# A change to a kernel

A Trainium2 kernel in raw Bass. Each change is traced through the code before it is run; then its result is given, and at the end why.

## The inputs

From the reference program:

~~~python
kernel_name = 'mk_xattn_ffn_d1_seqx_r4_ae4b90'
~~~

The reference program's inputs, by name, type and shape:

~~~text
x: float32 [4, 512, 512]
ctx_512: float32 [4, 512, 128]
L0_xattn_W0: float32 [8, 128, 64]
L0_xattn_a_self0: float32 [8, 64]
L0_xattn_a_neigh0: float32 [8, 64]
L0_xattn_b0: float32 [8, 64]
L0_xattn_W1: float32 [8, 512, 64]
L0_xattn_a_self1: float32 [8, 64]
L0_xattn_a_neigh1: float32 [8, 64]
L0_xattn_b1: float32 [8, 64]
L0_ffn_W1: float32 [2048, 512]
L0_ffn_W2: float32 [512, 2048]
~~~

## The kernel

This version passes the check below. Parts that the changes do not touch are left out, as marked.

~~~python
import concourse.bass as bass
from concourse import mybir
from contextlib import ExitStack
FP32 = mybir.dt.float32
FP16 = mybir.dt.float16
BF16 = mybir.dt.bfloat16
ALU = mybir.AluOpType
ACT = mybir.ActivationFunctionType
AX = mybir.AxisListType
P = 128
G, N, F_IN = 4, 512, 128
H, F_OUT = 8, 64
D = H * F_OUT
FF = 2048
RT = N // P
NT = G * RT
KD = D // P
KF = FF // P
FC = FF // D
HK = KF // 2
# ... lines 21 to 25 left out
ROUND16 = 1536.0
class Chain:
    def __init__(self, eng, sem, base=0):
        self.eng, self.sem, self.base, self.n = eng, sem, base, 0
# ... lines 30 to 32 left out
    def add(self, ins):
        self.n += 1
        ins.then_inc(self.sem, 1)
def general_attention(nc, A, x2, ident, sb, pb, sem):
# ... lines 37 to 40 left out
    hT = sb("gp_hT", [P, KD, N], FP32)
    W = [sb("gp_gat_w0", [P, 1, D], FP32), sb("gp_gat_w1", [P, KD, D], FP32)]
# ... lines 43 to 69 left out
    const_in, x_in, t_out, t_in = sem("g_const_in"), sem("g_x_in"), sem("g_t_out"), sem("g_t_in")
    chain, v_ready, var_ready, rstd_ready, mask_ready = (sem(s) for s in (
        "g_chain", "g_v_ready", "g_var_ready", "g_rstd_ready", "g_mask_ready"))
# ... lines 73 to 80 left out
    with nc.Block() as block:
# ... lines 82 to 106 left out
        def _(pe):
# ... lines 108 to 110 left out
            with pe.Fori(0, G) as g:
                pe.wait_ge(x_in, 32 * g + 32)
                for l in range(2):
                    XT = ctxT if l == 0 else hT
# ... lines 115 to 274 left out
def feed_forward(nc, A, x2, wq, wdeq, ident16, sb, pb, sem):
# ... lines 276 to 292 left out
    hid = sb("gp_hidden", [P, 2, FF], FP32)
    ham = sb("gp_h_absmax", [P, 2, 4], FP32)
# ... lines 295 to 298 left out
    ps_1 = [pb(f"gp_ps_1_{i}", [P, D], FP32) for i in range(2)]
    ps_h = [pb(f"gp_ps_h_{i}", [P, HK * P], FP16) for i in range(2)]
    ps_2 = pb("gp_ps_2", [P, D], FP32)
    half_set, chain, xvar, xrstd, xq, xdq_ready = (sem(s) for s in (
        "f_half_set", "f_chain", "f_xvar", "f_xrstd", "f_xq", "f_xdq"))
    xT, xqT_ready, f1, silu, hq, hT, hqT_a, hqT_b, f2, outr = (sem(s) for s in (
        "f_xT", "f_xqT", "f_f1", "f_silu", "f_hq", "f_hT", "f_hqT_a", "f_hqT_b", "f_f2", "f_out"))
    stored = [sem(f"f_stored{i}") for i in range(2)]
    with nc.Block() as block:
# ... lines 308 to 323 left out
        def _(pe):
# ... lines 325 to 336 left out
            def hidden(n, j, first=False):
                pe.wait_ge(xqT_ready, n + 1)
                for c in range(FC):
                    if not (first and c < 2):
                        pe.wait_ge(silu, FC * n + c - 1)
                    for kc in range(KD):
                        last = nc.tensor.matmul(ps_1[c % 2][:], xqT[:, j, kc, :], w1q[:, kc, c * D:(c + 1) * D],
                                                start=(kc == 0), stop=(kc == KD - 1))
                    last.then_inc(f1, 1)
            def project(n, j, first=False):
# ... lines 347 to 349 left out
                for c in range(HK):
                    last = nc.tensor.transpose(ps_h[0][:, c * P:(c + 1) * P], h16[:, j, c * P:(c + 1) * P], ident16[:])
# ... lines 352 to 354 left out
                for c in range(HK):
                    last = nc.tensor.transpose(ps_h[1][:, c * P:(c + 1) * P],
# ... lines 357 to 361 left out
                for kc in range(KF):
                    if kc == HK:
                        pe.wait_ge(hqT_b, n + 1)
                    last = nc.tensor.matmul(ps_2[:], hqT[:, j, kc, :], w2q[:, kc, :],
# ... lines 366 to 388 left out
        def _(act):
# ... lines 390 to 404 left out
            def copy_hT(n, j):
                act.wait_ge(hT, 2 * n + 1)
                if not (isinstance(n, int) and n < 2):
                    act.wait_ge(f2, n - 1)
                nc.scalar.activation(hqT[:, j, 0:HK].rearrange("p c n -> p (c n)"), ps_h[0][:], ACT.Copy,
                                     bias=-ROUND16).then_inc(hqT_a, 1)
# ... lines 411 to 431 left out
        def _(dve):
            def dequant_x():
                nc.vector.tensor_scalar(xdq[:], xan[:], wdeq[:, 0:1], None, ALU.mult).then_inc(xdq_ready, 1)
            PER_X, PER_T = RT * 4 + 1 + 4, 4
            def prepare_x(g, link):
# ... lines 437 to 449 left out
                for t in range(RT):
                    link.add(nc.vector.tensor_reduce(xam[:, t:t + 1], xc[:, t, :], AX.X, ALU.max,
                                                     apply_absolute_value=True))
# ... lines 453 to 461 left out
                for t in range(RT):
                    qv = q16[:, g % 2, t, :] if isinstance(g, int) else \
                        q16[:, bass.ds(g % 2, 1), t, :].rearrange("p o d -> p (o d)")
                    last = nc.vector.tensor_scalar(qv, xc[:, t, :], xA[:, t:t + 1], ROUND16, ALU.mult, ALU.add)
                last.then_inc(xq, 1)
            def round_h(n, j, link, first=False):
                dve.wait_ge(silu, FC * (n + 1))
                link(nc.vector.tensor_reduce(ham[:, j, 0:1], hid[:, j, :], AX.X, ALU.max, apply_absolute_value=True))
                link(nc.vector.tensor_scalar(ham[:, j, 1:2], ham[:, j, 0:1], QMIN_SCALE, 1.0 / QMAX, ALU.max, ALU.mult))
                link(nc.vector.reciprocal(ham[:, j, 2:3], ham[:, j, 1:2]))
                link(nc.vector.tensor_scalar(ham[:, j, 3:4], ham[:, j, 1:2], wdeq[:, 1:2], None, ALU.mult))
                if not first:
                    dve.wait_ge(hT, 2 * (n - 1))
                nc.vector.tensor_scalar(h16[:, j, :], hid[:, j, :], ham[:, j, 2:3], ROUND16,
                                        ALU.mult, ALU.add).then_inc(hq, 1)
            def copy_hT(n, j, first=False):
                dve.wait_ge(hT, 2 * n + 2)
                if not first:
                    dve.wait_ge(f2, n - 1)
                nc.vector.tensor_scalar(hqT[:, j, HK:KF].rearrange("p c n -> p (c n)"), ps_h[1][:], -ROUND16, None,
                                        ALU.add).then_inc(hqT_b, 1)
            def result(n, j, first=False):
                dve.wait_ge(f2, n + 1)
                if not first:
                    dve.wait_ge(stored[j], 8 * (n - j))
                xv = x2[:, n, :] if isinstance(n, int) else x2[:, bass.ds(n, 1), :].rearrange("p o d -> p (o d)")
                nc.vector.scalar_tensor_tensor(out=res[:, j, :], in0=ps_2[:], scalar=ham[:, j, 3:4], in1=xv,
                                               op0=ALU.mult, op1=ALU.add).then_inc(outr, 1)
# ... lines 490 to 501 left out
            per_g, base = RT * PER_T + PER_X, link.n
# ... lines 503 to 521 left out
def wait(eng, sem, value):
    if not isinstance(value, int) or value > 0:
        eng.wait_ge(sem, value)
# ... lines 525 to 528 left out
def one_neighbour(nc, A, wq, wdeq, ident, ident16, verdict, sb, pb, sem):
    NS = 6
    PC = FF
    X = sb("x_all", [P, NT, D], FP32)
    raw = sb("w_raw", [P, NS, PC], FP32)
    slot = [[0, 1, 2, 3], [4, 5, 0, 1]]
    w16 = sb("w_rounded", [P, 2, PC], FP16)
# ... lines 536 to 538 left out
    ones = sb("ones", [P, P], FP32)
    w0 = sb("w0", [P, D], FP32)
    w1 = sb("w1", [P, KD, D], FP32)
    b0T = sb("b0T", [P, KD], FP32)
# ... lines 543 to 547 left out
    idx = sb("idx", [P, NT, 1], mybir.dt.uint32)
    idx2 = sb("idx2", [P, NT, 1], mybir.dt.uint32)
    cg = sb("ctx_gathered", [P, RT, F_IN], FP32)
    yT = sb("yT", [P, N], FP32)
    E = sb("elu_exp", [P, 2, D], FP32)
    hT = sb("hT", [P, KD, N], FP32)
    gb = sb("gat_out", [P, 2, D], FP32)
    junk = sb("squares", [P, D], FP32)
# ... lines 556 to 565 left out
    xdq = sb("x_dequant", [P, 2, 2], FP32)
    nhalf = sb("neg_half", [P, 2], FP32)
    phalf = sb("half", [P, 64], FP32)
    rest = sb("wait_carrier", [P, 1], FP32)
# ... lines 570 to 575 stand in the diff
    b1h = h16[0:96, 0, 0:2 * D].bitcast(BF16).rearrange("p (k d) -> p k d", k=2)
    hqT = sb("hqT", [P, 2, KF, P], BF16)
    res = sb("result", [P, 2, D], FP32)
    norms = sb("norms", [P, 10], FP32)
    rown = sb("ctx_norms", [P, NT], FP32)
# ... lines 581 to 586 stand in the diff
    slack = sb("slack", [P, 1], FP32)
    a_row, b0_row = raw[0:1, 4, :], raw[0:1, 5, 0:D]
    ps_x = pb("ps_x", [P, D], FP16)
    ps_1 = [pb(f"ps_1_{i}", [P, D], FP32) for i in range(2)]
    ps_h = [pb(f"ps_h_{i}", [P, HK * P], FP16) for i in range(2)]
    ps_2 = pb("ps_2", [P, D], FP32)
    ps_g = [pb(f"ps_g{i}", [P, D], FP32) for i in range(2)]
    idx_dram = nc.dram_tensor("idx_scratch", [NT * P, 1], mybir.dt.uint32)
    idx_v = idx_dram.ap().rearrange("(g p t) o -> p g (t o)", g=G, t=RT)
    ctx_rows = A["ctx"].rearrange("g n f -> (g n) f")
    x_v = A["x"].rearrange("g (p t) d -> p g (t d)", t=RT)
    out_v = A["out"].rearrange("g (p t) d -> p g (t d)", t=RT)
    ff_v = [A["ff1"].rearrange("(c p) f -> p c f", p=P), A["ff2"].rearrange("(c p) d -> p c d", p=P)]
# ... lines 600 to 616 stand in the diff
            def load_x(g):
                sp.dma_start(X[:, g * RT:(g + 1) * RT, :].rearrange("p t d -> p (t d)"), x_v[:, g, :]).then_inc(x_in[g], 16)
            def load_piece(i, c):
                dst, src = raw[:, slot[i][c], :], ff_v[i]
                n = KD if i == 0 else KF
                src = src[:, c * n // KD:(c + 1) * n // KD, :].rearrange("p c f -> p (c f)") if i == 0 else \
                    src[:, c * n // KD:(c + 1) * n // KD, :]
                if i:
                    dst = dst.rearrange("p (c f) -> p c f", f=D)
                sp.dma_start(dst, src).then_inc(ff_in[i][c], 16)
            load_x(0)
            sp.dma_start(w0[:], A["w0"]).then_inc(w0_in, 16)
# ... lines 629 to 644 stand in the diff
            sp.wait_ge(rounded, KD + 2)
            sp.dma_start(a_row, A["a_flat"]).then_inc(row_in, 16)
            sp.dma_start(b0_row, A["b0row"]).then_inc(row_in, 16)
            with sp.Fori(0, G) as g:
                for t in range(RT):
                    j = t % 2
                    sp.wait_ge(outr, RT * g + t + 1)
                    sp.dma_start(out_v[:, bass.ds(g, 1), t * D:(t + 1) * D], res[:, j:j + 1, :]).then_inc(stored[j], 16)
            for j in range(2):
                sp.wait_ge(stored[j], 16 * (NT // 2))
        @block.gpsimd
        def _(pool):
            for n, i in enumerate((ident, ident16)):
                nc.gpsimd.memset(i[:], 0.0).then_inc(id_set, 1)
                pool.wait_ge(id_set, 2 * n + 1)
# ... lines 660 to 681 stand in the diff
            def add_x(n, j):
                pool.wait_ge(g1_done, n + 1)
                x = at(X, n)
                nc.gpsimd.tensor_tensor(x, x, gb[:, j, :], ALU.add).then_inc(x2_done, 1)
            def root(m):
                pool.wait_ge(xvar, m + 1)
                nc.gpsimd.tensor_tensor(xrs[:], xve[:], nhalf[:], ALU.pow).then_inc(xrstd, 1)
            second_places(0)
# ... lines 690 to 705 stand in the diff
            nc.gpsimd.tensor_tensor(rms[:], rms[:], phalf[:, 0:NT], ALU.pow).then_inc(pow2_out, 1)
        @block.tensor
        def _(pe):
# ... lines 709 to 725 stand in the diff
                    if t == 0:
                        pe.wait_ge(h0_done, KD * (g + 1))
                    if t >= 2:
                        pe.wait_ge(g1_done, RT * g + t - 1)
                    ps = ps_g[(t + 1) % 2]
                    nc.tensor.matmul(ps[:], sel[:], b1p[:], start=True, stop=False)
                    for c in range(KD):
                        last = nc.tensor.matmul(ps[:], hT[:, c, t * P:(t + 1) * P], w1[:, c, :],
                                                start=False, stop=(c == KD - 1))
                    last.then_inc(g1_mm, 1)
            def transpose_x(n, i):
                if i % 2 == 0:
                    pe.wait_ge(xq, n // 2 + 1 if isinstance(n, int) else (n - i) // 2 + i // 2 + 1)
                wait(pe, xqT_ready, n)
                for c in range(KD):
                    last = nc.tensor.transpose(ps_x[:, c * P:(c + 1) * P],
                                               q16[:, i // 2, i % 2, c * P:(c + 1) * P], ident16[:])
                last.then_inc(xT, 1)
            w1q = wq[0][:].rearrange("p (c f) -> p c f", c=KD)
# ... lines 745 to 750 stand in the diff
                        last = nc.tensor.matmul(ps_1[c % 2][:], xqT[:, j, kc, :], w1q[:, kc, c * D:(c + 1) * D],
                                                start=(kc == 0), stop=(kc == KD - 1))
                    last.then_inc(f1, 1)
            def transpose_h(n, j):
                pe.wait_ge(hq, n + 1)
                for b, copied in enumerate((hqT_a, hqT_b)):
                    wait(pe, copied, n)
                    for c in range(HK):
                        k = b * HK + c
# ... lines 760 to 813 stand in the diff
                act.wait_ge(ff_in[i][c], 16)
                wait(act, asq_done, KD * i + c)
                nc.scalar.activation(hid[:, 1, :], raw[:, slot[i][c], :], ACT.Abs,
                                     accum_out=wsums[:, i, c:c + 1]).then_inc(asq_done, 1)
            def round_piece(i, c):
                n = KD * i + c
# ... lines 820 to 832 stand in the diff
                    nc.scalar.activation(E[:, (t + 1) % 2, :], ps_g[(t + 1) % 2][:], ACT.Exp).then_inc(e1, 1)
            def squares(g):
                act.wait_ge(x_in[g], 16)
                for t in range(RT):
                    n = RT * g + t
                    wait(act, sq_done, n)
                    nc.scalar.activation(junk[:], X[:, n, :], ACT.Square,
                                         accum_out=sumsq[:, n:n + 1]).then_inc(sq_done, 1)
            def copy_xT(n, j):
                act.wait_ge(xT, n + 1)
                wait(act, f1, FC * (n - 1))
                nc.scalar.activation(xqT[:, j].rearrange("p c n -> p (c n)"), ps_x[:], ACT.Copy,
                                     bias=-ROUND16).then_inc(xqT_ready, 1)
            def silus(n, i):
                if i % 2 == 0:
                    act.wait_ge(xdq_ready, (n - i) // 2 + i // 2 + 1)
                wait(act, hq, n - 1)
                for c in range(FC):
                    act.wait_ge(f1, FC * n + c + 1)
                    nc.scalar.activation(hid[:, i % 2, c * D:(c + 1) * D], ps_1[c % 2][:], ACT.Silu,
                                         scale=xdq[:, i // 2, i % 2:i % 2 + 1]).then_inc(silu, 1)
            def copy_hT(n, j):
                act.wait_ge(hTt, 2 * n + 1)
# ... lines 856 to 905 stand in the diff
                link(nc.vector.max(top[:, n, :], X[:, n, :]))
                link(nc.vector.max_index(place[:, n % 2, :], top[:, n, :], X[:, n, :]))
                nc.vector.tensor_scalar(idx[:, n, :], place[:, n % 2, 0:1], float(N - 1), float(n // RT * N),
                                        ALU.min, ALU.add).then_inc(idx_ready, 1)
            def split_b1():
                dve.wait_ge(b_in, 32)
                link(nc.vector.memset(sel[:], 0.0))
                for k in range(3):
                    last = nc.vector.memset(sel[32 * k:32 * k + 1, :], 1.0)
                last.then_inc(sel_set, 1)
# ... lines 916 to 922 left out
            def weight_scale(i):
                dve.wait_ge(asq_done, KD * (i + 1))
                nc.vector.tensor_reduce(wsum[:, i:i + 1], wsums[:, i, :], AX.X, ALU.add).then_inc(summed, 2)
                dve.wait_ge(wtotal, i + 1)
# ... lines 927 to 945 stand in the diff
                    n = RT * g + t
                    k = (t + 1) % 2
                    dve.wait_ge(e1, n + 1)
                    link(nc.vector.tensor_scalar(E[:, k, :], E[:, k, :], 1.0, -1.0, ALU.min, ALU.add))
                    wait(dve, x2_done, n - 1)
                    nc.vector.tensor_tensor(gb[:, t % 2, :], ps_g[k][:], E[:, k, :], ALU.max).then_inc(g1_done, 1)
            def statistics(g, q):
                dve.wait_ge(x2_done, RT * g + 2 * q + 2)
                for t in range(2):
                    link.add(nc.vector.bn_stats(xst[:, t, :], at(X, RT * g + 2 * q + t)))
                dve.wait_ge(chain, link.base + link.n)
# ... lines 957 to 959 left out
                dve.wait_ge(chain, link.base + link.n)
# ... lines 961 to 964 left out
                dve.wait_ge(chain, link.base + link.n)
                link(nc.vector.tensor_reduce(xam[:], xc[:], AX.X, ALU.max, apply_absolute_value=True))
            def round_x(g, q):
                dve.wait_ge(xrstd, 2 * g + q + 1)
                link(nc.vector.tensor_tensor(xan[:], xam[:], xrs[:], ALU.mult))
                link(nc.vector.tensor_scalar(xan[:], xan[:], QMIN_SCALE, 1.0 / QMAX, ALU.max, ALU.mult))
                link(nc.vector.reciprocal(xiv[:], xan[:]))
                link(nc.vector.tensor_tensor(xA[:], xiv[:], xrs[:], ALU.mult))
                wait(dve, silu, FC * (RT * (g - 1) + 2 * q + 2))
                nc.vector.tensor_scalar(xdq[:, q, :], xan[:], wdeq[:, 0:1], None, ALU.mult).then_inc(xdq_ready, 1)
                for t in range(2):
                    last = nc.vector.tensor_scalar(q16[:, q, t, :], xc[:, t, :], xA[:, t:t + 1], ROUND16,
# ... lines 977 to 984 stand in the diff
                wait(dve, hTt, 2 * (n - 1))
                nc.vector.tensor_scalar(h16[:, j, :], hid[:, j, :], ham[:, j, 2:3], ROUND16,
                                        ALU.mult, ALU.add).then_inc(hq, 1)
            def copy_hT(n, j):
                dve.wait_ge(hTt, 2 * n + 2)
                wait(dve, f2, n - 1)
                nc.vector.tensor_scalar(hqT[:, j, HK:KF].rearrange("p c n -> p (c n)"), ps_h[1][:], -ROUND16, None,
                                        ALU.add).then_inc(hqT_b, 1)
            def result(n, j):
                dve.wait_ge(chain, link.base + link.n)
                dve.wait_ge(f2, n + 1)
# ... lines 996 to 1026 stand in the diff
                dve.wait_ge(n_mm, 1)
                link.add(nc.vector.memset(sq0[:, 10:16], 0.0))
                link.add(nc.vector.memset(sq0[:, 48:64], 0.0))
                link.add(nc.vector.tensor_reduce(sq0[:, 0:1], ps_g[1][0:1, 0:P], AX.X, ALU.max))
                link(nc.vector.tensor_copy(sq0[:, 2:10], ps_g[0][0:1, 1:9]))
                link.add(nc.vector.tensor_copy(sq0[:, 10:11], ps_g[0][0:1, 0:1]))
                link(nc.vector.tensor_scalar(rms[:], sumsq[:], 1.0 / N, EPS, ALU.mult, ALU.add))
                dve.sem_inc(pow_in, 1)
                dve.sem_inc(pow2_in, 1)
            def bound_rest():
# ... lines 1037 to 1047 left out
                nc.vector.tensor_scalar(small[:, 8:9], small[:, 6:7], 2.1 / -MASK_VAL, 256.0 / -MASK_VAL,
                                        ALU.mult, ALU.add).then_inc(c_ready, 1)
            def row_slack():
                dve.wait_ge(c_mm, 1)
                dve.wait_ge(pow2_out, 1)
# ... lines 1053 to 1056 left out
                link(nc.vector.scalar_tensor_tensor(out=far[:, 0, :], in0=rms[:], scalar=bnd[:], in1=far[:, 0, :],
                                                    op0=ALU.mult, op1=ALU.add))
                link(nc.vector.tensor_tensor(far[:, 1, :], top[:, :, 0], top[:, :, 1], ALU.subtract))
                link(nc.vector.tensor_tensor(far[:, 1, :], far[:, 1, :], far[:, 0, :], ALU.subtract))
                nc.vector.tensor_reduce(slack[:], far[:, 1, :], AX.X, ALU.min).then_inc(v_in, 1)
            link = Chain(dve, chain)
            link.add(nc.vector.memset(ones[:], 1.0))
            dve.wait_ge(chain, link.n)
            dve.sem_inc(ones_set, 1)
            dve.wait_ge(x_in[0], 16)
# ... lines 1067 to 1107 stand in the diff
        def scope(c):
            return (lambda n, s, d: c.enter_context(nc.sbuf_tensor(n, s, d)),
                    lambda n, s, d: c.enter_context(nc.psum_tensor(n, s, d)),
                    lambda n: c.enter_context(nc.semaphore(n)))
        sb, pb, sem = scope(ctx)
        ident = sb("ident", [P, P], FP32)
        ident16 = sb("ident16", [P, P], FP16)
        verdict = sb("verdict", [1, 1], mybir.dt.int32)
        wq = [sb("w1q", [P, KD * FF], BF16), sb("w2q", [P, KF * D], BF16)]
        wdeq = sb("w_dequant", [P, 2], FP32)
# ... lines 1118 to 1154 left out
~~~

## The check

Each version is built for the chip and then run in the instruction-level simulator with its race detector on. The run must end, and the outputs must be finite and agree with the reference within bounds. A version can fail by a data race, a semaphore race, a deadlock, NaN or inf, wrong values, a read of memory that it has not written, or a refusal by the build. The simulator fills memory that was never written with NaN and refuses most reads of bytes that still belong to an earlier tile.

## Change 1, to the kernel above

~~~diff
--- before.py
+++ after.py
@@ -570,6 +570,7 @@
     q16 = sb("x_rounded", [P, 2, 2, D], FP16)
     xqT = sb("xqT", [P, 2, KD, P], BF16)
     hid = sb("hidden", [P, 2, FF], FP32)
+    hmx = sb("h_chunk_max", [P, FC], FP32)
     ham = sb("h_absmax", [P, 2, 4], FP32)
     h16 = sb("h_rounded", [P, 2, FF], FP16)
     b1r = hid[0:96, 0, 0:2 * D].rearrange("p (k d) -> p k d", k=2)
@@ -581,6 +582,7 @@
     sq0 = sb("squared_row", [1, 64], FP32)
     rt0 = sb("root_row", [1, 64], FP32)
     small = sb("small", [1, 16], FP32)
+    warm = sb("warm", [1, 2], FP32)
     bnd = sb("bound", [P, 1], FP32)
     rms = sb("rms", [P, NT], FP32)
     far = sb("far", [P, 2, NT], FP32)
@@ -600,17 +602,24 @@
     names = ("id_set ones_set sel_set half_set chain summed wtotal scaled rounded clipped wq_done idx_ready "
              "b1_ready yT_mm yT_cp h0_mm e0 h0_done g1_mm e1 g1_done sq_done x2_done xvar xrstd xq xdq_ready "
              "xT xqT_ready f1 silu hq hTt hqT_a hqT_b f2 outr asq_done norm_sq norm_ready n_mm pow_in pow_out "
-             "c_ready c_mm v_in v_mm verdict_ready pow2_in pow2_out").split()
+             "c_ready warmed c_mm v_in v_mm verdict_ready pow2_in pow2_out").split()
     S = {n: sem("s_" + n) for n in names}
     (id_set, ones_set, sel_set, half_set, chain, summed, wtotal, scaled, rounded, clipped, wq_done, idx_ready,
      b1_ready, yT_mm, yT_cp, h0_mm, e0, h0_done, g1_mm, e1, g1_done, sq_done, x2_done, xvar, xrstd, xq, xdq_ready,
      xT, xqT_ready, f1, silu, hq, hTt, hqT_a, hqT_b, f2, outr, asq_done, norm_sq, norm_ready, n_mm, pow_in, pow_out,
-     c_ready, c_mm, v_in, v_mm, verdict_ready, pow2_in, pow2_out) = (S[n] for n in names)
+     c_ready, warmed, c_mm, v_in, v_mm, verdict_ready, pow2_in, pow2_out) = (S[n] for n in names)
     x_in = [sem(f"s_x_in{g}") for g in range(G)]
     ff_in = [[sem(f"s_ff_in{i}_{c}") for c in range(KD)] for i in range(2)]
     w0_in, w1_in, b_in, ctx_in, row_in = (sem(f"s_{n}") for n in ("w0_in", "w1_in", "b_in", "ctx_in", "row_in"))
-    idx_out, idx2_in, cg_in = (sem(f"s_{n}") for n in ("idx_out", "idx2_in", "cg_in"))
+    idx_out, cg_in = [sem("s_idx_out0"), sem("s_idx_out")], sem("s_cg_in")
+    idx2_in = [sem(f"s_idx2_in{t}") for t in range(RT)]
     stored = [sem(f"s_stored{i}") for i in range(2)]
+    def store_places(eng, g):
+        eng.dma_start(idx_v[:, g, :], idx[:, g * RT:(g + 1) * RT, :].rearrange("p t o -> p (t o)")).then_inc(idx_out[min(g, 1)], 16)
+    def first_banks(g):
+        if isinstance(g, int) and g < 2:
+            return ps_1[0], [ps_g[1], ps_1[1], ps_g[0], ps_1[0]]
+        return ps_g[0], [ps_g[1], ps_g[0], ps_g[1], ps_g[0]]
     with nc.Block() as block:
         @block.sync
         def _(sp):
@@ -629,16 +638,20 @@
             sp.dma_start(b0T[:], A["b0T"]).then_inc(b_in, 16)
             sp.dma_start(b1[:], A["b"][1].partition_broadcast(96)).then_inc(b_in, 16)
             load_x(1)
+            sp.wait_ge(x_in[0], 16)
             sp.dma_start(w1[:], A["w1"].rearrange("(c p) d -> p c d", p=P)).then_inc(w1_in, 16)
-            for c in range(KD):
-                load_piece(0, c)
+            sp.wait_ge(w1_in, 16)
             load_x(2)
-            for c in range(2):
-                load_piece(1, c)
+            sp.wait_ge(x_in[2], 16)
             load_x(3)
-            for c in range(2, KD):
-                sp.wait_ge(rounded, c - 1)
-                load_piece(1, c)
+            sp.wait_ge(x_in[3], 16)
+            pieces = [(i, c) for i in range(2) for c in range(KD)]
+            for n, (i, c) in enumerate(pieces):
+                if n >= 2:
+                    sp.wait_ge(ff_in[pieces[n - 2][0]][pieces[n - 2][1]], 16)
+                if (i, c) >= (1, 2):
+                    sp.wait_ge(rounded, c - 1)
+                load_piece(i, c)
             sp.wait_ge(rounded, 3)
             sp.dma_start(raw[:, 2, :].rearrange("p (t f) -> p t f", f=F_IN),
                          A["ctx"].rearrange("g (t p) f -> p (g t) f", p=P)).then_inc(ctx_in, 16)
@@ -660,22 +673,25 @@
                 nc.gpsimd.affine_select(out=i[:], in_=i[:], compare_op=ALU.not_equal, fill=1.0, base=0,
                                         pattern=[[-1, P]], channel_multiplier=1).then_inc(id_set, 1)
             nc.gpsimd.memset(nhalf[:], -0.5)
+            nc.gpsimd.memset(warm[:], 0.0).then_inc(id_set, 1)
             nc.gpsimd.memset(phalf[:], 0.5).then_inc(half_set, 1)
             pool.wait_ge(half_set, 1)
             def second_places(g):
-                pool.wait_ge(idx_ready, RT * (g + 1))
-                pool.dma_start(idx_v[:, g, :], idx[:, g * RT:(g + 1) * RT, :].rearrange("p t o -> p (t o)")
-                               ).then_inc(idx_out, 16)
-                pool.wait_ge(idx_out, 16 * (g + 1))
+                if g:
+                    pool.wait_ge(idx_ready, RT * (g + 1))
+                    store_places(pool, g)
+                    pool.wait_ge(idx_out[1], 16 * g)
+                else:
+                    pool.wait_ge(idx_out[0], 16)
                 for t in range(RT):
                     n = RT * g + t
                     nc.gpsimd.indirect_dma_start(
                         out=idx2[:, n, :], out_offset=None, in_=idx_dram.ap(),
-                        in_offset=bass.IndirectOffsetOnAxis(ap=idx[:, n, :], axis=0)).then_inc(idx2_in, 16)
+                        in_offset=bass.IndirectOffsetOnAxis(ap=idx[:, n, :], axis=0)).then_inc(idx2_in[t], 16)
             def gather(g):
-                pool.wait_ge(idx2_in, 16 * RT * (g + 1))
                 wait(pool, yT_mm, g)
                 for t in range(RT):
+                    pool.wait_ge(idx2_in[t], 16 * (g + 1))
                     nc.gpsimd.indirect_dma_start(
                         out=cg[:, t, :], out_offset=None, in_=ctx_rows,
                         in_offset=bass.IndirectOffsetOnAxis(ap=idx2[:, RT * g + t, :], axis=0)).then_inc(cg_in, 16)
@@ -690,16 +706,21 @@
             gather(0)
             second_places(1)
             gather(1)
-            for g in range(G):
-                for t in range(RT):
-                    add_x(RT * g + t, t % 2)
-                    if t % 2:
-                        root(2 * g + t // 2)
-                if g == 0:
-                    second_places(2)
-                    second_places(3)
-                if g + 2 < G:
-                    gather(g + 2)
+            for n in range(2 * RT):
+                add_x(n, n % 2)
+                if n in (RT - 1, RT + 1):
+                    root((n - RT) // 2 + 1)
+            second_places(2)
+            gather(2)
+            second_places(3)
+            for g in range(1, G):
+                for q in range(2):
+                    root(2 * g + q)
+                if g == 1:
+                    gather(3)
+                if g + 1 < G:
+                    for t in range(RT):
+                        add_x(RT * (g + 1) + t, t % 2)
             pool.wait_ge(pow_in, 1)
             nc.gpsimd.tensor_tensor(rt0[:], sq0[:], phalf[0:1, :], ALU.pow).then_inc(pow_out, 1)
             pool.wait_ge(pow2_in, 1)
@@ -709,17 +730,23 @@
             def weight_total(i):
                 pe.wait_ge(summed, 2 * i + 2)
                 nc.tensor.matmul(ps_2[:, i:i + 1], ones[:], wsum[:, i:i + 1], start=True, stop=True).then_inc(wtotal, 1)
-            def gat_first(g):
-                wait(pe, g1_done, RT * g)
+            def gat_transpose(g):
+                if not (isinstance(g, int) and g < 2):
+                    pe.wait_ge(g1_done, RT * g)
                 pe.wait_ge(cg_in, 16 * RT * (g + 1))
                 for t in range(RT):
-                    last = nc.tensor.transpose(ps_g[0][:, t * P:(t + 1) * P], cg[:, t, :], ident[:])
+                    last = nc.tensor.transpose(first_banks(g)[0][:, t * P:(t + 1) * P], cg[:, t, :], ident[:])
                 last.then_inc(yT_mm, 1)
-                pe.wait_ge(yT_cp, g + 1)
-                for c in range(KD):
-                    if c >= 2:
+            def gat_first(g, pieces=range(KD)):
+                early = isinstance(g, int) and g < 2
+                for c in pieces:
+                    if c == 0:
+                        pe.wait_ge(yT_cp, g + 1)
+                    if early and c in (0, 2):
+                        wait(pe, g1_done, RT * g - 1 + c // 2)
+                    if not early and c >= 2:
                         pe.wait_ge(h0_done, KD * g + c - 1)
-                    nc.tensor.matmul(ps_g[(c + 1) % 2][:], w0[:, c * P:(c + 1) * P], yT[:],
+                    nc.tensor.matmul(first_banks(g)[1][c][:], w0[:, c * P:(c + 1) * P], yT[:],
                                      start=True, stop=True).then_inc(h0_mm, 1)
             def gat_second(g, tiles):
                 for t in tiles:
@@ -745,6 +772,8 @@
             w2q = wq[1][:].rearrange("p (c d) -> p c d", c=KF)
             def hidden(n, j):
                 pe.wait_ge(xqT_ready, n + 1)
+                if isinstance(n, int) and n == 0:
+                    pe.wait_ge(h0_done, KD * 2)
                 for c in range(FC):
                     wait(pe, silu, FC * n + c - 1)
                     for kc in range(KD):
@@ -760,54 +789,77 @@
                         last = nc.tensor.transpose(ps_h[b][:, c * P:(c + 1) * P], h16[:, j, k * P:(k + 1) * P],
                                                    ident16[:])
                     last.then_inc(hTt, 1)
-            def project(n, j):
-                wait(pe, outr, n)
-                pe.wait_ge(hqT_a, n + 1)
-                for kc in range(KF):
-                    if kc == HK:
-                        pe.wait_ge(hqT_b, n + 1)
+            def project(n, j, part):
+                if part == 0:
+                    wait(pe, outr, n)
+                pe.wait_ge((hqT_a, hqT_b)[part], n + 1)
+                for kc in range(part * HK, (part + 1) * HK):
                     last = nc.tensor.matmul(ps_2[:], hqT[:, j, kc, :], w2q[:, kc, :],
                                             start=(kc == 0), stop=(kc == KF - 1))
-                last.then_inc(f2, 1)
-            def body(g, final=False):
+                if part == 1:
+                    last.then_inc(f2, 1)
+            def body(g, gat=True, final=False):
                 for i in range(RT):
                     n = RT * g + i
+                    transpose_h(n, i % 2)
                     if not (final and i == RT - 1):
                         hidden(n + 1, (i + 1) % 2)
-                    if not final and i < 2:
-                        if i == 0:
-                            gat_first(g + 1)
-                        gat_second(g + 1, (2 * i, 2 * i + 1))
-                    transpose_h(n, i % 2)
+                    if gat and i == 0:
+                        gat_transpose(g + 1)
+                    project(n, i % 2, 0)
+                    if gat and i == 0:
+                        gat_first(g + 1, (0, 1))
+                    if final and i == RT - 1:
+                        slack_row()
+                    project(n, i % 2, 1)
+                    if gat and i == 0:
+                        gat_first(g + 1, (2, 3))
+                    if gat and i in (1, 2):
+                        gat_second(g + 1, (2 * i - 2,))
                     if not (final and i >= 2):
                         transpose_x(n + 2, (i + 2) % RT)
-                    project(n, i % 2)
+                    if gat and i in (1, 2):
+                        gat_second(g + 1, (2 * i - 1,))
+                    if final and i == 1:
+                        norm_sums()
+                    if final and i == 2:
+                        spread_bound()
+            def norm_sums():
+                pe.wait_ge(norm_ready, 1)
+                nc.tensor.matmul(ps_g[0][0:1, 0:9], ones[:, 0:1], norms[:, 1:10], start=True, stop=True)
+                nc.tensor.transpose(ps_g[1][0:1, 0:P], norms[:, 0:1], ident[:]).then_inc(n_mm, 1)
+            def spread_bound():
+                pe.wait_ge(c_ready, 1)
+                nc.tensor.matmul(ps_g[0][:, 16:17], ones[0:1, :], small[0:1, 8:9], start=True, stop=True).then_inc(c_mm, 1)
+            def slack_row():
+                pe.wait_ge(v_in, 1)
+                nc.tensor.transpose(ps_g[1][0:1, 0:P], slack[:], ident[:]).then_inc(v_mm, 1)
             pe.wait_ge(id_set, 4)
             pe.wait_ge(ones_set, 1)
             pe.wait_ge(w0_in, 16)
+            gat_transpose(0)
             gat_first(0)
             pe.wait_ge(w1_in, 16)
             pe.wait_ge(sel_set, 1)
             pe.wait_ge(b1_ready, 1)
-            gat_second(0, range(RT))
+            gat_second(0, (0, 1, 2))
+            gat_transpose(1)
+            gat_second(0, (3,))
+            gat_first(1)
+            gat_second(1, (0,))
             weight_total(0)
+            gat_second(1, (1, 2))
             transpose_x(0, 0)
+            gat_second(1, (3,))
             transpose_x(1, 1)
             pe.wait_ge(wq_done, KD)
             hidden(0, 0)
             weight_total(1)
             pe.wait_ge(scaled, 2)
-            body(0)
+            body(0, gat=False)
             with pe.Fori(1, G - 1) as g:
                 body(g)
-            pe.wait_ge(norm_ready, 1)
-            nc.tensor.matmul(ps_g[0][0:1, 0:9], ones[:, 0:1], norms[:, 1:10], start=True, stop=True)
-            nc.tensor.transpose(ps_g[1][0:1, 0:P], norms[:, 0:1], ident[:]).then_inc(n_mm, 1)
-            pe.wait_ge(c_ready, 1)
-            nc.tensor.matmul(ps_g[0][:, 16:17], ones[0:1, :], small[0:1, 8:9], start=True, stop=True).then_inc(c_mm, 1)
-            body(G - 1, final=True)
-            pe.wait_ge(v_in, 1)
-            nc.tensor.transpose(ps_g[1][0:1, 0:P], slack[:], ident[:]).then_inc(v_mm, 1)
+            body(G - 1, gat=False, final=True)
         @block.scalar
         def _(act):
             def sum_piece(i, c):
@@ -820,13 +872,22 @@
                 wait(act, wq_done, n - 1)
                 nc.scalar.activation(w16[:, c % 2, :], raw[:, slot[i][c], :], ACT.Copy, scale=wscale[:, i:i + 1],
                                      bias=ROUND16).then_inc(rounded, 1)
+            def copy_yT(g):
+                act.wait_ge(yT_mm, g + 1)
+                wait(act, h0_mm, KD * g)
+                nc.scalar.copy(yT[:], first_banks(g)[0][:]).then_inc(yT_cp, 1)
             def gat_first(g):
-                act.wait_ge(yT_mm, g + 1)
-                nc.scalar.copy(yT[:], ps_g[0][:]).then_inc(yT_cp, 1)
                 for c in range(KD):
                     act.wait_ge(h0_mm, KD * g + c + 1)
-                    nc.scalar.activation(E[:, (c + 1) % 2, :], ps_g[(c + 1) % 2][:], ACT.Exp,
+                    if isinstance(g, int) and g < 2:
+                        if c >= 2:
+                            act.wait_ge(h0_done, KD * g + c - 1)
+                        else:
+                            wait(act, g1_done, RT * g - 1 + c if g else 0)
+                    nc.scalar.activation(E[:, (c + 1) % 2, :], first_banks(g)[1][c][:], ACT.Exp,
                                          bias=b0T[:, c:c + 1]).then_inc(e0, 1)
+            def warm_silu():
+                nc.scalar.activation(warm[0:1, 1:2], warm[0:1, 0:1], ACT.Silu).then_inc(warmed, 1)
             def gat_second(g, tiles):
                 for t in tiles:
                     act.wait_ge(g1_mm, RT * g + t + 1)
@@ -856,50 +917,76 @@
                 wait(act, f2, n - 1)
                 nc.scalar.activation(hqT[:, j, 0:HK].rearrange("p c n -> p (c n)"), ps_h[0][:], ACT.Copy,
                                      bias=-ROUND16).then_inc(hqT_a, 1)
-            def body(g, final=False):
+            def body(g, gat=True, final=False, between=()):
                 for i in range(RT):
                     n = RT * g + i
+                    copy_hT(n, i % 2)
                     if not (final and i == RT - 1):
                         silus(n + 1, (i + 1) % RT)
-                    if not final and i < 2:
-                        if i == 0:
-                            gat_first(g + 1)
-                        gat_second(g + 1, (2 * i, 2 * i + 1))
-                    copy_hT(n, i % 2)
+                    if gat and i == 0:
+                        copy_yT(g + 1)
+                        gat_first(g + 1)
+                    if gat and i in (1, 2):
+                        gat_second(g + 1, (2 * i - 2,))
                     if not (final and i >= 2):
                         copy_xT(n + 2, i % 2)
+                    if gat and i in (1, 2):
+                        gat_second(g + 1, (2 * i - 1,))
+                    if gat and i < 3:
+                        act.wait_ge(warmed, 3 * (g - 1) + i + 1)
+                        warm_silu()
+                    if i < len(between):
+                        between[i]()
+            def square_ctx():
+                act.wait_ge(ctx_in, 16)
+                nc.scalar.activation(raw[:, 3, :], raw[:, 2, :], ACT.Square).then_inc(norm_sq, 1)
+                nc.scalar.activation(junk[:], w0[:], ACT.Square, accum_out=norms[:, 1:2]).then_inc(norm_sq, 1)
+                nc.scalar.activation(raw[:, 0, :], w1[:].rearrange("p c d -> p (c d)"), ACT.Square).then_inc(norm_sq, 1)
+            def square_rows():
+                act.wait_ge(row_in, 32)
+                nc.scalar.activation(raw[0:1, 1, :], a_row, ACT.Square).then_inc(norm_sq, 1)
+                act.wait_ge(norm_sq, 4)
+                nc.scalar.activation(junk[0:1, :], b0_row, ACT.Square, accum_out=sq0[:, 1:2]).then_inc(norm_sq, 1)
+            act.wait_ge(id_set, 5)
+            warm_silu()
+            squares(0)
+            act.wait_ge(idx_ready, RT)
+            store_places(act, 0)
+            squares(1)
+            squares(2)
+            squares(3)
             act.wait_ge(b_in, 32)
-            squares(0)
+            copy_yT(0)
             gat_first(0)
             for t in range(RT):
+                gat_second(0, (t,))
+                if t == 2:
+                    copy_yT(1)
                 sum_piece(0, t)
-                gat_second(0, (t,))
+            gat_first(1)
+            gat_second(1, (0,))
             act.wait_ge(scaled, 1)
-            for c in range(KD):
-                round_piece(0, c)
-            squares(1)
+            round_piece(0, 0)
+            gat_second(1, (1,))
+            round_piece(0, 1)
+            gat_second(1, (2,))
             copy_xT(0, 0)
+            round_piece(0, 2)
+            gat_second(1, (3,))
             copy_xT(1, 1)
+            round_piece(0, 3)
+            for c in range(2):
+                sum_piece(1, c)
             silus(0, 0)
-            for c in range(KD):
+            for c in range(2, KD):
                 sum_piece(1, c)
             act.wait_ge(scaled, 2)
             for c in range(KD):
                 round_piece(1, c)
-            squares(2)
-            squares(3)
-            body(0)
-            act.wait_ge(ctx_in, 16)
-            nc.scalar.activation(raw[:, 3, :], raw[:, 2, :], ACT.Square).then_inc(norm_sq, 1)
-            nc.scalar.activation(junk[:], w0[:], ACT.Square, accum_out=norms[:, 1:2]).then_inc(norm_sq, 1)
-            nc.scalar.activation(raw[:, 0, :], w1[:].rearrange("p c d -> p (c d)"), ACT.Square).then_inc(norm_sq, 1)
-            act.wait_ge(row_in, 32)
-            nc.scalar.activation(raw[0:1, 1, :], a_row, ACT.Square).then_inc(norm_sq, 1)
-            act.wait_ge(norm_sq, 4)
-            nc.scalar.activation(junk[0:1, :], b0_row, ACT.Square, accum_out=sq0[:, 1:2]).then_inc(norm_sq, 1)
+            body(0, gat=False)
             with act.Fori(1, G - 1) as g:
                 body(g)
-            body(G - 1, final=True)
+            body(G - 1, gat=False, final=True, between=(square_ctx, square_rows))
         @block.vector
         def _(dve):
             def index(n):
@@ -927,19 +1014,19 @@
                 link(nc.vector.tensor_scalar(wdeq[:, i:i + 1], ps_2[:, i:i + 1], 1.0 / (D * FF), QMIN_SCALE,
                                              ALU.mult, ALU.max))
                 nc.vector.reciprocal(wscale[:, i:i + 1], wdeq[:, i:i + 1]).then_inc(scaled, 1)
-            def clip_pieces(i):
-                for c in range(KD):
-                    dve.wait_ge(rounded, KD * i + c + 1)
-                    link(nc.vector.tensor_scalar(w16[:, c % 2, :], w16[:, c % 2, :], ROUND16 - 1, ROUND16 + 1,
-                                                 ALU.max, ALU.min))
-                    nc.vector.tensor_scalar(wq[i][:, c * PC:(c + 1) * PC], w16[:, c % 2, :], -ROUND16, None,
-                                            ALU.add).then_inc(wq_done, 1)
+            def clip_piece(i, c):
+                dve.wait_ge(rounded, KD * i + c + 1)
+                link(nc.vector.tensor_scalar(w16[:, c % 2, :], w16[:, c % 2, :], ROUND16 - 1, ROUND16 + 1,
+                                             ALU.max, ALU.min))
+                nc.vector.tensor_scalar(wq[i][:, c * PC:(c + 1) * PC], w16[:, c % 2, :], -ROUND16, None,
+                                        ALU.add).then_inc(wq_done, 1)
             def gat_first(g):
                 for c in range(KD):
                     k = (c + 1) % 2
+                    ps = first_banks(g)[1][c]
                     dve.wait_ge(e0, KD * g + c + 1)
                     link(nc.vector.tensor_scalar(E[:, k, :], E[:, k, :], 1.0, -1.0, ALU.min, ALU.add))
-                    nc.vector.scalar_tensor_tensor(out=hT[:, c, :], in0=ps_g[k][:], scalar=b0T[:, c:c + 1],
+                    nc.vector.scalar_tensor_tensor(out=hT[:, c, :], in0=ps[:], scalar=b0T[:, c:c + 1],
                                                    in1=E[:, k, :], op0=ALU.add, op1=ALU.max).then_inc(h0_done, 1)
             def gat_second(g, tiles):
                 for t in tiles:
@@ -977,8 +1064,12 @@
                                                    ALU.mult, ALU.add)
                 last.then_inc(xq, 1)
             def round_h(n, j):
-                dve.wait_ge(silu, FC * (n + 1))
-                link(nc.vector.tensor_reduce(ham[:, j, 0:1], hid[:, j, :], AX.X, ALU.max, apply_absolute_value=True))
+                for c in range(FC):
+                    dve.wait_ge(silu, FC * n + c + 1)
+                    link.add(nc.vector.tensor_reduce(hmx[:, c:c + 1], hid[:, j, c * D:(c + 1) * D], AX.X, ALU.max,
+                                                     apply_absolute_value=True))
+                dve.wait_ge(chain, link.base + link.n)
+                link(nc.vector.tensor_reduce(ham[:, j, 0:1], hmx[:], AX.X, ALU.max))
                 link(nc.vector.tensor_scalar(ham[:, j, 1:2], ham[:, j, 0:1], QMIN_SCALE, 1.0 / QMAX, ALU.max, ALU.mult))
                 link(nc.vector.reciprocal(ham[:, j, 2:3], ham[:, j, 1:2]))
                 link.add(nc.vector.tensor_scalar(ham[:, j, 3:4], ham[:, j, 1:2], wdeq[:, 1:2], None, ALU.mult))
@@ -996,31 +1087,38 @@
                 wait(dve, stored[j], 8 * (n - j))
                 nc.vector.scalar_tensor_tensor(out=res[:, j, :], in0=ps_2[:], scalar=ham[:, j, 3:4], in1=at(X, n),
                                                op0=ALU.mult, op1=ALU.add).then_inc(outr, 1)
-            def body(g, final=False, between=()):
-                between = list(between)
+            def body(g, gat=True, final=False, between=()):
                 for i in range(RT):
                     n = RT * g + i
-                    round_h(n, i % 2)
                     if not (isinstance(n, int) and n == 0):
                         result(n - 1, (i - 1) % 2)
-                    if not final:
-                        if i == 0:
-                            gat_first(g + 1)
-                        if i < 2:
-                            gat_second(g + 1, (2 * i, 2 * i + 1))
-                        if i in (1, 2):
-                            statistics(g + 1, i - 1)
                     copy_hT(n, i % 2)
-                    if not final and i in (1, 2):
-                        round_x(g + 1, i - 1)
-                    if between:
-                        between.pop(0)()
+                    if i == 0:
+                        round_x(g, 1)
+                    if not (final and i == RT - 1):
+                        round_h(n + 1, (i + 1) % 2)
+                    if gat and i == 0:
+                        gat_first(g + 1)
+                    if not final and i == 2:
+                        statistics(g + 1, 0)
+                    if gat and i in (1, 2):
+                        gat_second(g + 1, (2 * i - 2,))
+                    if not final and i == 2:
+                        round_x(g + 1, 0)
+                    if gat and i in (1, 2):
+                        gat_second(g + 1, (2 * i - 1,))
+                    if not final and i == 3:
+                        statistics(g + 1, 1)
+                    if i < len(between):
+                        between[i]()
             def norm_squares():
-                dve.wait_ge(norm_sq, 5)
+                dve.wait_ge(norm_sq, 3)
                 link(nc.vector.tensor_reduce(rown[:], raw[:, 3, :].rearrange("p (t f) -> p t f", f=F_IN), AX.X, ALU.add))
                 link.add(nc.vector.tensor_reduce(norms[:, 0:1], rown[:], AX.X, ALU.max))
                 link.add(nc.vector.tensor_reduce(norms[:, 2:10], raw[:, 0, :].rearrange("p (c h o) -> p h c o", c=KD, o=F_OUT),
                                                  AX.XY, ALU.add))
+            def row_squares():
+                dve.wait_ge(norm_sq, 5)
                 link(nc.vector.tensor_reduce(sq0[:, 16:48], raw[0:1, 1, :].rearrange("p (a o) -> p a o", o=F_OUT), AX.X, ALU.add))
                 dve.sem_inc(norm_ready, 1)
             def bound():
@@ -1067,41 +1165,49 @@
             for t in range(RT):
                 index(t)
             split_b1()
-            dve.wait_ge(x_in[1], 16)
-            for t in range(RT):
-                index(RT + t)
+            for g in (1, 2):
+                dve.wait_ge(x_in[g], 16)
+                for t in range(RT):
+                    index(RT * g + t)
             dve.wait_ge(w0_in, 16)
             gat_first(0)
-            gat_second(0, (0, 1))
-            gat_second(0, (2, 3))
+            dve.wait_ge(x_in[3], 16)
+            for t in range(RT):
+                gat_second(0, (t,))
+                index(RT * 3 + t)
+            gat_first(1)
             weight_scale(0)
             statistics(0, 0)
+            gat_second(1, (0,))
             round_x(0, 0)
+            clip_piece(0, 0)
+            gat_second(1, (1,))
+            clip_piece(0, 1)
+            gat_second(1, (2,))
             statistics(0, 1)
-            round_x(0, 1)
-            clip_pieces(0)
-            for g in range(2, G):
-                dve.wait_ge(x_in[g], 16)
-                for t in range(RT):
-                    index(RT * g + t)
+            clip_piece(0, 2)
+            gat_second(1, (3,))
+            clip_piece(0, 3)
+            round_h(0, 0)
             weight_scale(1)
-            clip_pieces(1)
-            body(0)
-            norm_squares()
+            for c in range(KD):
+                clip_piece(1, c)
+            body(0, gat=False)
             base = link.n
-            per_g = RT * 4 + KD + RT + 2 * (2 + 1 + 2 + 2 + 1) + 2 * 4
+            per_g = RT * (FC + 4) + KD + RT + 2 * (2 + 1 + 2 + 2 + 1) + 2 * 4
             with dve.Fori(1, G - 1) as g:
                 link = Chain(dve, chain, base + (g - 1) * per_g)
                 body(g)
                 assert link.n == per_g, (link.n, per_g)
             link = Chain(dve, chain, base + (G - 2) * per_g)
-            bound()
-            bound_rest()
-            body(G - 1, final=True, between=[row_slack])
-            result(NT - 1, (NT - 1) % 2)
+            def bounds():
+                bound()
+                bound_rest()
+            body(G - 1, gat=False, final=True, between=(norm_squares, row_squares, bounds, row_slack))
             dve.wait_ge(v_mm, 1)
             link(nc.vector.tensor_reduce(small[:, 9:10], ps_g[1][0:1, 0:P], AX.X, ALU.min))
             nc.vector.tensor_scalar(verdict[:], small[:, 9:10], 0.0, None, ALU.is_gt).then_inc(verdict_ready, 1)
+            result(NT - 1, (NT - 1) % 2)
             dve.wait_ge(verdict_ready, 1)
 def attention_and_feed_forward(nc, A):
     with ExitStack() as ctx:
~~~

### Trace

1. Hunks in order.
 - Buffers: adds `hmx` [P,4] FP32 and `warm` [1,2] FP32.
 - Names: adds `warmed`, splits `idx_out` in two and `idx2_in` in four, adds `store_places` and `first_banks`.
 - SP: `load_x` and piece loads paced by `x_in`, `w1_in`, `ff_in`, `rounded`.
 - Pool: `warm` memset increments `id_set`; `second_places`/`gather` use the new semaphores; the `add_x`/`root`/`gather` order is rewritten.
 - PE: `gat_transpose` split from `gat_first`, early groups use ps_1 banks, `project` is in two parts, `body` is reordered, norm work moves into the final body.
 - ACT: `copy_yT`, `warm_silu`, reordered prologue and body.
 - DVE: `clip_piece`, chunked `round_h`, `round_x(g, 1)` moved to the next body, GAT tiles split one at a time around `round_x(g + 1, 0)`, new prologue, `per_g` changed.

2. Space and chain count. `hmx` adds 16 bytes and `warm` 8, so growth is small. `round_h` now adds FC partial reduces plus reduce, scale, reciprocal and `ham[:, j, 3:4]`: FC + 4 per tile. `per_g = RT * (FC + 4) + KD + RT + ...` agrees. The Fori body still holds two `statistics` and two `round_x`, so those terms stay.

3. Index path. `store_places(act, 0)` follows `act.wait_ge(idx_ready, RT)` and puts 16 on `idx_out[0]`. Pool waits for that 16. Groups 1 to 3 use `idx_out[1]` with 16, 32, 48, each waited before the next. Can two transfers share `idx2_in[t]`? `gather(0)` waits 16 on each before `second_places(1)`, `gather(1)` waits 32 before `second_places(2)`, and `gather(2)` waits 48 before `second_places(3)`. At most one is in flight on each.

4. PSUM in the prologue. `gat_transpose(0)` writes ps_1[0]; `gat_first(0)` writes ps_g[1], ps_1[1], ps_g[0], ps_1[0] after `yT_cp` 1. `gat_transpose(1)` rewrites ps_1[0]. Is its DVE reader finished? PE has passed `h0_done` 4 at `gat_second(0, ...)` t = 0, so yes. `gat_first(1)` c = 0 waits `g1_done` 3 (ps_g[1] free after t = 2) and c = 2 waits 4 (ps_g[0]). `hidden(0, 0)` waits `h0_done` 8 before taking ps_1. These orders hold.

5. E and yT. ACT's `gat_first(1)` waits `g1_done` 3 and 4 for c = 0, 1, then `h0_done` 5 and 6 for c = 2, 3. Both E slots are protected. `copy_yT(1)` waits `h0_mm` 4, so yT has been consumed.

6. SP pieces. Piece (1,2) reuses slot 0 after `rounded` 1 and (1,3) slot 1 after `rounded` 2. `round_piece` has read those slots by then.

7. Prologue roots on Pool. For n in 0..7, n = 3 gives `root((3 - 4) // 2 + 1)` = root(0) and n = 5 gives root(1). DVE: `statistics(0, 0)` raises xvar to 1 before `gat_second(1, (0,))`. `round_x(0, 0)` waits xrstd 1, served by root(0), which needs only `add_x(3)`, hence `g1_done` 4, already reached. `gat_second(1, (2,))` (n = 6) waits x2_done 5, from `add_x(4)` after root(0). `statistics(0, 1)` then raises xvar to 2 and releases root(1), after which Pool adds 6 and 7. `gat_second(1, (3,))` waits x2_done 6, from `add_x(5)`, which comes before root(1). The prologue moves forward.

8. Body(0), `gat=False`. DVE i = 0 runs `round_x(0, 1)` with xrstd 2. At i = 2 `statistics(1, 0)` waits x2_done 6 and sets xvar 3; `round_x(1, 0)` waits xrstd 3. Pool, after adds 0..7, `second_places(2)`, `gather(2)` (yT_mm 2 reached) and `second_places(3)`, runs root(2). At i = 3 `statistics(1, 1)` sets xvar 4 and root(3) follows. Body(0) completes.

9. Body(1), first trip of `dve.Fori(1, G - 1)`, with `gat` true and GAT group 2. Pool's list after root(3) is `gather(3)` (waits yT_mm 3, served by PE's `gat_transpose(2)` at i = 0), then `add_x(8)`, `add_x(9)`, `add_x(10)`, `add_x(11)`, and only then, at its g = 2, root(4) and root(5).
 - DVE i = 1: `gat_second(2, (0,))` and `(1,)` raise `g1_done` to 9 and 10. Pool adds 8 and 9, giving x2_done 10.
 - DVE i = 2: `statistics(2, 0)` waits x2_done 8 + 0 + 2 = 10, passes, and sets xvar 5. `gat_second(2, (2,))` is n = 10, waits x2_done 9, and makes `g1_done` 11.
 - Next on DVE is `round_x(g + 1, 0)`: `dve.wait_ge(xrstd, 2 * g + q + 1)` with group 2 and q = 0 waits for 5.

10. Can xrstd reach 5 there? Its only producer is `root`, one increment each; root(0) to root(3) have given 4. Root(4) stands behind `add_x(11)`, whose wait is `pool.wait_ge(g1_done, n + 1)` = 12. `g1_done` stands at 11. The twelfth increment is DVE's `gat_second(2, (3,))`, which the new body places after `round_x(g + 1, 0)`. DVE waits for Pool and Pool waits for DVE.

11. Could the index reading be off by a tile? For i = 2, `2 * i - 2` is 2 and `2 * i - 1` is 3, so tile 3 of the group is indeed n = 11. Pool's static loop has `if g + 1 < G: for t in range(RT): add_x(RT * (g + 1) + t, t % 2)` under g = 1, covering 8 to 11 without a root between. The prologue avoided this by placing root(0) after n = 3 and root(1) after n = 5; here no root sits between tiles 10 and 11. No timing changes either queue's order of waits, so the cycle is certain.

12. Remaining places. `warmed` is 1 from the prologue and the waits 3*(g - 1) + i + 1 match each time. `id_set` totals 5, matching ACT's wait; PE's wait for 4 can see the extra increment only if the warm memset finished ahead of the last `affine_select`, and the GpSimd queue is strict FIFO according to the Trainium skill's "PSUM — Partial Sum Buffer". That page does not directly order the two completions, so a small doubt remains. The final chain norm_ready, n_mm, c_ready, c_mm, v_in, v_mm is ordered consistently on PE and DVE, but lies after the block.

13. Weighing. The id_set doubt is small and schedule-dependent. The xrstd 5 / g1_done 12 cycle in the first trip of the Fori body is met on every schedule. The forecast is a deadlock between the vector and GpSimd queues, with the other engines then stalling behind them.

Verdict before the run: it deadlocks (chance of passing: 4 in 100).

### Result

The version read memory that it had not written, or went out of bounds.

~~~text
RuntimeError: Attempt to read data for sbuf tensor w_dequant (id: 11) accessed memory that's uninitialized
~~~

## Trying a fix

The message names `w_dequant`, the buffer `wdeq`. Column 1 is written only by `weight_scale(1)`, yet the changed DVE prologue calls `round_h(0, 0)` before it, and `round_h` multiplies by `wdeq[:, 1:2]` to make `ham[:, 0, 3:4]`. Only column 0 exists then. The old `body(0)` ran `round_h` after both scales. The repair must write column 1 first; swapping the two calls does that, keeps `round_h` ahead of the second clips, and needs nothing that waits for `hq`. The cycle of steps 9 to 11 is separate and lies behind this fault: root(4) needs a place between `add_x(9)` and `add_x(11)`, and root(6) likewise. Changing DVE alone would not do, because PE and ACT also put tile 3 after the transpose and copy that `round_x(g + 1, 0)` feeds.

~~~diff
--- before.py
+++ after.py
@@ -715,5 +715,5 @@
             second_places(3)
             for g in range(1, G):
-                for q in range(2):
+                for q in range(min(g - 1, 1), 2):
                     root(2 * g + q)
                 if g == 1:
@@ -722,4 +722,6 @@
                     for t in range(RT):
                         add_x(RT * (g + 1) + t, t % 2)
+                        if t == 1:
+                            root(2 * (g + 1))
             pool.wait_ge(pow_in, 1)
             nc.gpsimd.tensor_tensor(rt0[:], sq0[:], phalf[0:1, :], ALU.pow).then_inc(pow_out, 1)
@@ -1189,6 +1191,6 @@
             gat_second(1, (3,))
             clip_piece(0, 3)
+            weight_scale(1)
             round_h(0, 0)
-            weight_scale(1)
             for c in range(KD):
                 clip_piece(1, c)
~~~

Column 1 is written and waited for before `round_h(0, 0)` reads it. Pool runs roots 0 to 7 once each, with root(4) after `add_x(9)` and root(6) after `add_x(13)`; each needs only the `x2_done` count already given. Chain counts and space stay the same. The remaining risk is a race in the large reordering, such as the fifth `id_set` increment or a left-out line, so passing is likely but not sure. Chance of passing: 82 in 100.

The patched version passed the check.

The run confirms the swap together with the new root order; no run tested the swap or the root order alone, and the patched version was not run on a chip. The patch cures the fault. It gives up `round_h(0, 0)` overlapping the sums of the second weight, since `weight_scale(1)` first waits for `asq_done` 8. Another place to mend is the multiply into `ham[:, j, 3:4]`: only `result` reads that column, so it could be computed later.

## Why change 1 failed

The rule that decides the case, no read before the first write, is the check's. Before the change `weight_scale(1)` preceded `body(0)`, where `round_h(0, 0)` stood, and both run on the vector queue, so the write of column 1 came first in program order. The write also goes through `link`, whose wait on `chain` (its body is among the left-out lines) lets it complete before the read. A chip would be harmed by the code's own order: tile 0 would be scaled by stale SBUF content, and the later write of `wdeq` does not recompute `ham[:, 0, 3:4]`.

The trace in hindsight. Step 7 walked the vector prologue for `xvar`, `xrstd` and `x2_done` and ended "The prologue moves forward". It never visited `round_h(0, 0)` before `weight_scale(1)`. Step 2 even listed `ham[:, j, 3:4]`, but only counted its chain increment; whether its operand `wdeq[:, 1:2]` was already written went unchecked.

Step 13 therefore ranked wrongly, since this read comes in the prologue, before the Fori body.

The deadlock of steps 9 to 11 recounts correctly. It was not run, because the read stopped the version first. The patched version does not have it: `if t == 1:` places root(4) after `add_x(9)`, whose wait is `g1_done` 10.

To carry over. When a call is moved ahead of another in a prologue, list every operand it reads, down to the column, and find the call that first writes it, besides tracing the semaphores. A deadlock found later in the program does not rank first until the straight-line code before it has been checked for such reads.
